# Node phase of rounds 0 and 3: two PSUM areas for the turned windows, a longer TensorE lag, and the source of the node ranks in round 0

A Trainium2 kernel in raw Bass, reviewed for correctness before it was run.

## The reference

~~~python
import numpy as np
import jax
import jax.numpy as jnp
def _softmax(x, axis=-1):
    return jax.nn.softmax(x, axis=axis)
def _gelu(x):
    return jax.nn.gelu(x, approximate=True)
def _silu(x):
    return jax.nn.silu(x)
def _sigmoid(x):
    return jax.nn.sigmoid(x)
def _layernorm(x, axis=-1, eps=1e-05):
    m = jnp.mean(x, axis=axis, keepdims=True)
    v = jnp.var(x, axis=axis, keepdims=True)
    return (x - m) / jnp.sqrt(v + eps)
def _scatter_add(tgt, idx, src, axis=0):
    return tgt.at[idx].add(src)
def _segment_sum(src, seg, n):
    return jax.ops.segment_sum(src, seg, n)
kernel_name = 'mk_gnn_preln_d2_gnn_r8_b67702'
def setup_inputs(seed: int=0):
    np.random.seed(seed)
    _w = jnp.asarray
    def _rec_inputs():
        import jax
        import jax.numpy as jnp
        _gk = jax.random.key(seed)
        x = -0.0001006 + 1 * jax.random.normal(jax.random.fold_in(_gk, 1), (12500, 96), jnp.float32)
        src = jax.random.randint(jax.random.fold_in(_gk, 2), (200000,), 0, 12500, jnp.int32)
        dst = jax.random.randint(jax.random.fold_in(_gk, 3), (200000,), 0, 12500, jnp.int32)
        _o = jnp.argsort(dst, stable=True)
        src = src[_o]
        dst = dst[_o]
        edge_attr_32 = 0.000196303 + 1.00016 * jax.random.normal(jax.random.fold_in(_gk, 12), (200000, 32), jnp.float32)
        return (x, src, dst, edge_attr_32)
    x, src, dst, edge_attr_32 = _rec_inputs()
    def _L0_gnn_setup():
        import jax, jax.numpy as jnp
        import numpy as np
        N_NODES = 6250
        N_EDGES = 100000
        D_FEAT = 96
        L = 0.5
        key = jax.random.key(seed)
        k1, k2, k3 = jax.random.split(key, 3)
        h = jax.random.normal(k1, (N_NODES, D_FEAT), dtype=jnp.float32)
        src = jax.random.randint(k2, (N_EDGES,), 0, N_NODES, dtype=jnp.int64)
        dst = jax.random.randint(k3, (N_EDGES,), 0, N_NODES, dtype=jnp.int64)
        return {'h': h, 'src': src, 'dst': dst}
    _L0_gnn_all = _L0_gnn_setup()
    _L0_gnn_in = {k: v for k, v in _L0_gnn_all.items() if k in ()}
    del _L0_gnn_all
    def _L1_gnn_setup():
        import jax, jax.numpy as jnp
        import numpy as np
        N, E = (6250, 100000)
        DIN = DOUT = 96
        DE = 32
        def _egnn_conv(x, src, dst, edge_attr, W_msg, W_edge, W_root, b):
            msg = x[src] @ W_msg + edge_attr @ W_edge
            agg = jax.ops.segment_max(msg, dst, num_segments=x.shape[0])
            agg = jnp.where(jnp.isneginf(agg), 0.0, agg)
            return agg + x @ W_root + b
        key = jax.random.key(seed)
        ks = jax.random.split(key, 10)
        rn = lambda k, sh, sc: jax.random.normal(k, sh, jnp.float32) * sc
        return {'X': rn(ks[0], (N, DIN), 1.0), 'edge_index': jax.random.randint(ks[1], (2, E), 0, N, jnp.int32), 'edge_attr': rn(ks[2], (E, DE), 1.0), 'W1_msg': rn(ks[3], (DIN, DOUT), DIN ** (-0.5)), 'W1_edge': rn(ks[4], (DE, DOUT), DE ** (-0.5)), 'W1_root': rn(ks[5], (DIN, DOUT), DIN ** (-0.5)), 'b1': jnp.zeros((DOUT,), jnp.float32), 'W2_msg': rn(ks[6], (DOUT, DOUT), DOUT ** (-0.5)), 'W2_edge': rn(ks[7], (DE, DOUT), DE ** (-0.5)), 'W2_root': rn(ks[8], (DOUT, DOUT), DOUT ** (-0.5)), 'b2': jnp.zeros((DOUT,), jnp.float32)}
    _L1_gnn_all = _L1_gnn_setup()
    _L1_gnn_in = {k: v for k, v in _L1_gnn_all.items() if k in ('W1_msg', 'W1_edge', 'W1_root', 'b1', 'W2_msg', 'W2_edge', 'W2_root', 'b2')}
    del _L1_gnn_all
    return {'x': x, 'src': src, 'dst': dst, 'edge_attr_32': edge_attr_32, 'L1_gnn_W1_msg': _L1_gnn_in['W1_msg'], 'L1_gnn_W1_edge': _L1_gnn_in['W1_edge'], 'L1_gnn_W1_root': _L1_gnn_in['W1_root'], 'L1_gnn_b1': _L1_gnn_in['b1'], 'L1_gnn_W2_msg': _L1_gnn_in['W2_msg'], 'L1_gnn_W2_edge': _L1_gnn_in['W2_edge'], 'L1_gnn_W2_root': _L1_gnn_in['W2_root'], 'L1_gnn_b2': _L1_gnn_in['b2']}
def reference(x, src, dst, edge_attr_32, L1_gnn_W1_msg, L1_gnn_W1_edge, L1_gnn_W1_root, L1_gnn_b1, L1_gnn_W2_msg, L1_gnn_W2_edge, L1_gnn_W2_root, L1_gnn_b2):
    import jax
    import jax.numpy as jnp
    def _L0_gnn_ref(h, src, dst):
        import jax, jax.numpy as jnp
        import numpy as np
        N_NODES = 6250
        N_EDGES = 100000
        D_FEAT = 96
        L = 0.5
        N = h.shape[0]
        deg = jax.ops.segment_sum(jnp.ones_like(dst, dtype=h.dtype), dst, num_segments=N)
        inv_deg = (1.0 / jnp.maximum(deg, 1.0))[:, None]
        def mean_agg(x):
            msg_sum = jax.ops.segment_sum(x[src], dst, num_segments=N)
            return msg_sum * inv_deg
        neigh1 = mean_agg(h)
        neigh2 = mean_agg(neigh1)
        return L * neigh1 + (1.0 - L) * neigh2
    def _L1_gnn_ref(X, edge_index, edge_attr, W1_msg, W1_edge, W1_root, b1, W2_msg, W2_edge, W2_root, b2):
        import jax, jax.numpy as jnp
        import numpy as np
        N, E = (6250, 100000)
        DIN = DOUT = 96
        DE = 32
        def _egnn_conv(x, src, dst, edge_attr, W_msg, W_edge, W_root, b):
            msg = x[src] @ W_msg + edge_attr @ W_edge
            agg = jax.ops.segment_max(msg, dst, num_segments=x.shape[0])
            agg = jnp.where(jnp.isneginf(agg), 0.0, agg)
            return agg + x @ W_root + b
        src, dst = (edge_index[0], edge_index[1])
        c1 = jax.nn.leaky_relu(_egnn_conv(X, src, dst, edge_attr, W1_msg, W1_edge, W1_root, b1))
        c2 = jax.nn.leaky_relu(_egnn_conv(c1, src, dst, edge_attr, W2_msg, W2_edge, W2_root, b2))
        return c2
    edge_index = jnp.stack([src, dst])
    h = jnp.maximum(_layernorm(x, axis=-1), 0.0)
    x = x + _L0_gnn_ref(h, src, dst)
    h = jnp.maximum(_layernorm(x, axis=-1), 0.0)
    x = x + _L1_gnn_ref(h, edge_index, edge_attr_32, L1_gnn_W1_msg, L1_gnn_W1_edge, L1_gnn_W1_root, L1_gnn_b1, L1_gnn_W2_msg, L1_gnn_W2_edge, L1_gnn_W2_root, L1_gnn_b2)
    return x
_drawn_inputs = setup_inputs
def setup_inputs(seed=0):
    import zlib
    import numpy as np
    out = dict(_drawn_inputs(seed))
    spreads = {'L1_gnn_b1': (0.0, 0.308), 'L1_gnn_b2': (0.0, 0.31)}
    factors = {}
    for name, (base, spread) in spreads.items():
        noise = np.random.default_rng([zlib.crc32(name.encode()), seed]).standard_normal(out[name].shape)
        drawn = base * np.exp(spread * noise) if base else spread * noise
        out[name] = jnp.asarray(drawn.astype(out[name].dtype))
    for name, factor in factors.items():
        out[name] = (out[name] * factor).astype(out[name].dtype)
    return out
~~~

## The kernel before

This version passed the check below.

Parts that the change does not touch are left out, as marked.

~~~python
from contextlib import ExitStack
import numpy as np
import concourse.bass as bass
from concourse import mybir
F32 = mybir.dt.float32
BF16 = mybir.dt.bfloat16
I32 = mybir.dt.int32
U32 = mybir.dt.uint32
ALU = mybir.AluOpType
ACT = mybir.ActivationFunctionType
AXIS = mybir.AxisListType
P = 128
N, D = 12500, 96
E, DE = 200000, 32
GRP = 4
GROUPS = -(-E // (P * GRP))
COLS = GROUPS * GRP
SLOTS = P * COLS
RING = 8
UNIT = 4
HOTS = 4
SCANS = 4
PLAN = {r: {0: (15, 2), 1: (15, 3)} for r in (0, 1)} | {r: {0: (15, 0)} for r in (2, 3)}
SWEEPS = -(-GROUPS // RING)
LAST = GROUPS - (SWEEPS - 1) * RING
W = GRP * P
WHOLE = E // P
REST = E - P * WHOLE
SIDES = {r: {e: (SWEEPS - 1) // span for e, (span, _) in PLAN[r].items()} for r in PLAN}
ASIDE = {r: {(b + 1) * PLAN[r][e][0] * RING + PLAN[r][e][1]: (e, b) for e in PLAN[r] for b in range(SIDES[r][e])} for r in PLAN}
TILES = -(-N // P)
LEFT = N - (TILES - 1) * P
CHUNK = 7
CHUNKS = TILES // CHUNK
NPAD = P * TILES
X = D + 2
WIDE = NPAD + P
BIG = float(np.finfo(np.float32).max)
EPS = 1e-5
SLOPE = 0.01
ROUNDS = 4
ARENA = 10112
BANK = 512
PREP_START = 3
PREP_ALL = 17
PREP_MAX = 21
# ... lines 47 to 52 left out
def after(q, n):
    return q >= n if known(q) else True
def pipeline(engine, body, lag):
    first = 2 + lag + (2 + lag) % 2
    pairs = (CHUNKS - first - 1) // 2
# ... lines 58 to 62 left out
    for k in range(first + 2 * pairs, CHUNKS + lag):
        body(k, k % 2)
def has(k, lag):
    return 0 <= k - lag < CHUNKS if known(k) else True
def gnn(nc, x, srcs, cur, prev, nxt, cur_r, prev_r, eat, wm1, we1, wr1, b1, wm2, we2, wr2, b2, out):
    with ExitStack() as ctx:
        def sb(name, shape, dt=F32):
            return ctx.enter_context(nc.sbuf_tensor(name, shape, dt))
        def sem(name):
            return ctx.enter_context(nc.semaphore(name))
# ... lines 73 to 75 left out
        flags = nc.dram_tensor("flags", (SLOTS,), F32).ap()
        tables = [nc.dram_tensor(f"table{r}", (NPAD, D), F32).ap() for r in range(ROUNDS)]
# ... lines 78 to 95 left out
        def carve(at, shape, dt=F32, parts=P):
            n = int(np.prod(shape[1:]))
            w = n if dt == F32 else n // 2
            v = arena[0:parts, at:at + w]
            v = v if dt == F32 else v.bitcast(dt)
            names = "abcd"[:len(shape) - 1]
            if len(names) > 1:
# ... lines 103 to 109 left out
        runT, at = carve(at, [P, SCANS, GRP, D])
        assert max(at, at2) <= ARENA
        start_b, _ = carve(0, [P, COLS], BF16)
        win_c, at = carve(0, [P, 2, CHUNK, X])
        spread_c, at = carve(at, [P, 2, CHUNK, P])
        hbuf, at = carve(at, [P, 2, CHUNK, D])
        nout, at = carve(at, [P, 2, CHUNK, D])
        hT, at = carve(at, [D + 1, 2, CHUNK * P], parts=D + 1)
        tmp, at = carve(at, [P, CHUNK, D])
        win_f, at = carve(at, [X, 2, CHUNK, P], parts=X)
        assert at <= ARENA
        scale = sb("scale", [P, TILES])
        rel_c = sb("rel_c", [P, 2, CHUNK])
        node_rel = sb("node_rel", [P, TILES])
        tile_at = sb("tile_at", [P, TILES])
        stats = sb("stats", [P, 2, CHUNK, 6])
        mv = sb("mv", [P, 2, CHUNK, 2])
        std = sb("std", [P, 2, CHUNK])
        rstd = sb("rstd", [P, 2, CHUNK])
        nbias = sb("nbias", [P, 2, CHUNK])
        eps = sb("eps", [P, 1])
        ident = sb("ident", [P, P])
        ident_b = sb("ident_b", [P, P], BF16)
        upto_b = sb("upto_b", [P, P], BF16)
        ones_b = sb("ones_b", [P, 1], BF16)
        iota_0 = sb("iota_0", [P, P])
        iota_1 = sb("iota_1", [P, P])
        iota_b = sb("iota_b", [P, P], BF16)
        wcat = sb("wcat", [D + 1, 2, 2 * D])
        we = sb("we", [P, 2, D])
        ps = ctx.enter_context(nc.psum_tensor("ps", [P, 8 * BANK], F32))
        WIN, ROWS, RUNT, COUNT = 0, 2 * BANK, 6 * BANK, 2 * BANK
        IDS = 4 * BANK
        ids = ps[:, IDS:IDS + P]
        TRANS, PROD = 2 * BANK, 4 * BANK
        SPREAD = {0: (4 * BANK, 6 * BANK), 1: (0, 0), 2: (0, 0), 3: (4 * BANK, 6 * BANK)}
        LAG_SPREAD = {0: 1, 1: 0, 2: 0, 3: 1}
        LAG_PROD = {1: 2, 2: 2}
        LAGS = {0: 1, 1: 3, 2: 3, 3: 1}
        POOL_HOTS = {0: 3, 1: 7, 2: 5, 3: 4}
        rounds, sums, maxima, projected = range(ROUNDS), (0, 1), (2, 3), (1, 2)
        s_dst, s_next, s_src, s_w = sem("dst_in"), sem("next_dst_in"), sem("src_in"), sem("weights_in")
        s_row, flag_row, s_flags = sem("dst_rows_in"), sem("flag_row_steps"), sem("flags_stored")
        s_x = sems("x_in", range(CHUNKS // 2))
        const, xpad = sem("constants_made"), sem("x_padding_made")
        pool_go, dve_go = sem("pool_goes_on"), sem("dve_goes_on")
        prep, dveinit, cleared = sem("prep_steps"), sem("dve_init"), sem("comp_cleared")
        ranked = sem("ranks_in_psum")
        tail_in = sem("tail_rows_landed")
        side_in = {(r, e): [sem(f"side_rows_landed_{r}_{e}_half{k}") for k in range(2)] for r in rounds for e in PLAN[r]}
        landed = [sem(f"rows_landed_slot{k}") for k in range(RING)]
        fe_in = sems("flags_and_edge_features_in", maxima, 2)
        ids_ready, ids_placed = sem("node_ids_in_rows"), sem("column_numbers_in_psum")
        hot_ready, picked = sems("onehots_ready", rounds), sems("window_ready", rounds)
        folded = sems("window_in_comp", rounds)
        tile_ready, counted = sem("tile_onehots_ready"), sem("segments_counted")
        count_steps = sem("count_steps")
        rows_ps, scanned = sems("rows_in_psum", maxima), sems("scanned", maxima)
        runT_ps, runT_sb = sems("running_transposed", maxima), sems("running_in_sbuf", maxima)
        wins = sems("windows_copied", rounds)
        win_ps, win_sb = sems("windows_transposed", rounds), sems("windows_in_sbuf", rounds)
        spread_1h, spread_ps = sems("spread_onehots_of_pool", rounds), sems("nodes_in_psum", rounds)
        spread_1h_dve = sems("spread_onehots_of_dve", [r for r in rounds if POOL_HOTS[r] < CHUNK])
        rel_ready, stepA = sems("node_rel_ready", rounds), sems("node_steps", rounds)
        stats_done, aggr_done, std_done = (sems(n, (0, 1)) for n in ("stats_done", "aggr_done", "std_done"))
        rstd_done, nbias_done, normed = (sems(n, (0, 1)) for n in ("rstd_done", "nbias_done", "normed"))
        ht_ps, ht_sb = sems("transposed", projected), sems("transposes_copied", projected)
        prod, root_sb = sems("products_ready", projected), sems("root_ready", projected)
        out_sb = sems("table_rows_ready", projected)
        tstored = sems("table_stored", rounds, 2)
        out_stored = sem("output_stored")
        STEPS = {0: 4, 1: 2, 2: 2, 3: 3}
        READ = {0: 3, 1: 1, 2: 1, 3: 1}
        def table_view(t, q):
            return t[bass.ds(q * (CHUNK * P), CHUNK * P), :].rearrange("(t p) d -> p t d", p=P)
        def chunk(buffer, q):
            return buffer[:, bass.ds(q * (CHUNK * D), CHUNK * D)].rearrange("p (t d) -> p t d", t=CHUNK)
        def came(r, slot):
            return 16 * sum(min(WHOLE - g * GRP, GRP) for k in range(r) for g in range(slot, GROUPS, RING) if g not in ASIDE[k])
        def sweeps(engine, r, body):
            marked = sorted({g // RING for g in ASIDE[r]})
            def passed(i):
                return {seat: sum(g // RING < i and g % RING == seat for g in ASIDE[r]) for _, seat in PLAN[r].values()}
            body(0, RING, passed(0), {})
            next_to = 1
            for at in marked + [SWEEPS - 1]:
# ... lines 196 to 198 left out
                if at >= next_to:
                    body(at, RING if at < SWEEPS - 1 else LAST, passed(at), {g % RING: ASIDE[r][g] for g in ASIDE[r] if g // RING == at})
                next_to = at + 1
        def side_rows(engine, r, e, b, p):
# ... lines 203 to 221 left out
        def numbers(engine, ap, most=NPAD):
            return nc.values_load_multi_w_load_instructions(
                ap, engines=[engine], min_val=0, max_val=most,
                skip_runtime_bounds_check_because="ranks are below the count of nodes")[1]
        block = ctx.enter_context(nc.Block())
        @block.sync
        def _(sp):
# ... lines 229 to 249 left out
            def store_table(r):
                with sp.Fori(0, CHUNKS // 2) as i:
                    for s in range(2):
                        if r == 0:
                            sp.wait_ge(stepA[0], (i * 2 + s) * STEPS[0] + READ[0])
                        else:
                            sp.wait_ge(out_sb[r], i * 2 + (s + 1))
# ... lines 257 to 296 left out
            with sp.Fori(0, CHUNKS - 1) as q:
                sp.wait_ge(stepA[3], q * STEPS[3] + STEPS[3])
                sp.dma_start(table_view(out, q), chunk(xs, q)).then_inc(out_stored, 16)
            sp.wait_ge(stepA[3], CHUNKS * STEPS[3])
            t0 = TILES - CHUNK
            sp.dma_start(out[t0 * P:(TILES - 1) * P, :].rearrange("(t p) d -> p t d", p=P),
# ... lines 303 to 306 left out
        def _(pool):
            pool.memset(ident[:], 0.0).then_inc(const, 1)
            pool.memset(ident_b[:], 0.0).then_inc(const, 1)
            pool.memset(upto_b[:], 1.0).then_inc(const, 1)
# ... lines 311 to 325 left out
            for r in range(ROUNDS):
# ... lines 327 to 329 left out
                for g in range(GROUPS):
                    if g in ASIDE[r]:
                        continue
                    if g >= RING:
                        pool.wait_ge(used, (g - RING if g - RING not in ASIDE[r] else g - 2 * RING) + 1)
                    for j in range(GRP):
                        c = g * GRP + j
# ... lines 337 to 354 left out
        def _(act):
# ... lines 356 to 382 left out
            for r in range(ROUNDS):
                def copy_running(g, slot):
# ... lines 385 to 387 left out
                    act.copy(runT[:, slot % SCANS].rearrange("p k d -> p (k d)"),
                             ps[:, RUNT + slot % 2 * BANK:RUNT + slot % 2 * BANK + GRP * D]).then_inc(runT_sb[r], 1)
                def windows(g, slot):
                    act.wait_ge(picked[r], g + 1)
                    for j, at in enumerate(numbers(act.engine, base[0:1, bass.ds(g * GRP, GRP)])):
                        if not (known(g) and g == 0 and j == 0):
                            act.wait_ge(folded[r], g * GRP + j)
                        act.copy(comp[0:D, bass.ds(at, P)], ps[0:D, WIN + slot % 2 * BANK + j * P:WIN + slot % 2 * BANK + (j + 1) * P]
                                 ).then_inc(folded[r], 1)
                def extract(i, n, seen, here):
# ... lines 398 to 403 left out
                if r:
                    act.wait_ge(win_sb[r - 1], CHUNKS)
                    act.wait_ge(stepA[r - 1], CHUNKS * STEPS[r - 1])
                    if r - 1 in projected:
                        act.wait_ge(root_sb[r - 1], CHUNKS)
                else:
                    act.wait_ge(const, 12)
                    act.wait_ge(prep, PREP_ALL)
                act.copy(ids, iota_b[:, :]).then_inc(ids_placed, 1)
                if r in sums:
                    act.wait_ge(s_src, 16)
                    side_sums(act, r, 1)
                else:
                    sweeps(act, r, extract)
                    copy_running(GROUPS - 1, LAST - 1)
                    windows(GROUPS - 2, LAST - 2)
                    windows(GROUPS - 1, LAST - 1)
                if r == 0:
                    act.wait_ge(count_steps, 4)
                ahead = 1 if r == 1 else 2
                def starts_of(k):
                    return numbers(act.engine, node_base[0:1, bass.ds(k * CHUNK, CHUNK)])
                def windows_of(k, s, starts):
                    w = X if r == 0 else D
                    if after(k, 2):
                        act.wait_ge(win_ps[r], k - 1)
                    for j, at in enumerate(starts):
                        act.copy(win_f[0:w, s, j, :], comp[0:w, bass.ds(at, P)]).then_inc(wins[r], 1)
                def stage_rel(k, s):
                    if after(k, 2):
                        act.wait_ge(spread_1h[r], (k - 1) * POOL_HOTS[r])
                        if r in spread_1h_dve:
                            act.wait_ge(spread_1h_dve[r], (k - 1) * (CHUNK - POOL_HOTS[r]))
                    act.copy(rel_c[:, s], node_rel[:, bass.ds(k * CHUNK, CHUNK)]).then_inc(rel_ready[r], 1)
                def nodes(k, s):
                    if known(k) and k == 0:
                        if r:
                            stage_rel(0, 0)
                        first = starts_of(0)
                        act.wait_ge(folded[r], COLS)
                        windows_of(0, 0, first)
                        if ahead == 2:
                            windows_of(1, 1, starts_of(1))
                    if has(k, 0):
                        act.wait_ge(win_ps[r], k + 1)
                        if after(k, 2):
                            act.wait_ge(spread_ps[r], k - 1)
                        w = X if r == 0 else D
                        act.copy(win_c[:, s, :, 0:w], ps[:, 0:CHUNK * P].rearrange("p (t c) -> p t c", c=P)[:, :, 0:w]
                                 ).then_inc(win_sb[r], 1)
                    if r in projected and has(k, LAG_PROD[r] + 1):
                        q, qs = k - LAG_PROD[r] - 1, (s + LAG_PROD[r] + 1) % 2
                        act.wait_ge(prod[r], q + 1)
                        if after(q, 2):
                            act.wait_ge(tstored[r + 1][qs], (q - qs) * 8)
                        pv = ps[:, PROD:PROD + CHUNK * 256].rearrange("p (t c) -> p t c", c=256)
                        act.copy(nout[:, qs], pv[:, :, 0:D]).then_inc(out_sb[r], 1)
                        rv = pv[:, :, D:2 * D]
                        if known(q) and q == CHUNKS - 1:
                            act.wait_ge(prod[r], CHUNKS + 1)
                            rv = ps[:, SPREAD[r][qs]:SPREAD[r][qs] + CHUNK * P].rearrange("p (t c) -> p t c", c=P)[:, :, 0:D]
                        act.copy(chunk(root, q), rv).then_inc(root_sb[r], 1)
                    if r == 1 and has(k, 1):
                        deviation(1, k - 1, 1 - s)
                    if not known(k) or k + 1 < CHUNKS:
                        if r:
                            stage_rel(k + 1, 1 - s)
                    if not known(k) or k + ahead < CHUNKS:
                        windows_of(k + ahead, (s + ahead) % 2, starts_of(k + ahead))
                    if r == 1 and has(k, 1):
                        norm(1, k - 1, 1 - s)
                pipeline(act, nodes, LAGS[r])
        @block.tensor
        def _(pe):
            pe.wait_ge(const, 12)
            pe.wait_ge(prep, PREP_START)
            for a in range(0, COLS, BANK):
                b = min(a + BANK, COLS)
                pe.matmul(ps[:, a:b], upto_b[:, :], start_b[:, a:b], start=True, stop=True)
            for a in range(0, COLS, BANK):
                b = min(a + BANK, COLS)
                m = pe.matmul(ps[0:1, 4 * BANK + a:4 * BANK + b], ones_b[:, :], start_b[:, a:b], start=True, stop=True)
            m.then_inc(ranked, 1)
            for r in range(ROUNDS):
                def gathered(g, i, j, seen, here):
# ... lines 489 to 494 left out
                    held = GRP
                    if known(g) and g == GROUPS - 1:
                        pe.wait_ge(tail_in, (r + 1) * (16 * REST))
                        held = WHOLE - g * GRP
# ... lines 499 to 501 left out
                def sum_windows(i, n, seen, here):
                    w = X if r == 0 else D
                    for j in range(n):
                        g = i * RING + j
# ... lines 506 to 516 left out
                        if r == 0:
                            pe.wait_ge(tile_ready, g + 1)
                            last = known(g) and g == GROUPS - 1
                            pe.matmul(ps[0:1, COUNT:COUNT + GRP * TILES], ones_b[:, :],
                                      tile_hot[:, j % HOTS].rearrange("p k t -> p (k t)"),
                                      start=(known(g) and g == 0), stop=last, skip_group_check=True).then_inc(counted, 1)
                def rows_of(i, g, slot, seen, here):
                    u, q = slot // UNIT, slot % UNIT
# ... lines 525 to 527 left out
                    if after(g, 2):
                        pe.wait_ge(scanned[r], g - 1)
                    at = ROWS + slot % 2 * BANK
                    pe.matmul(ps[0:D, at:at + W], we[D:P, r - 2, :], fe[D:P, u, q * W:(q + 1) * W], start=True, stop=False)
                    for k in range(GRP):
                        m = pe.matmul(ps[0:D, at + k * P:at + (k + 1) * P], got[k][:, 0:D], ident[:, :],
                                      start=False, stop=(k == GRP - 1))
                    m.then_inc(rows_ps[r], 1)
                def back(g, slot):
# ... lines 537 to 539 left out
                    for k in range(GRP):
                        at = RUNT + slot % 2 * BANK + k * D
                        m = pe.transpose(ps[:, at:at + D], run[:, slot % SCANS, k * P:(k + 1) * P], ident[0:D, 0:D])
                    m.then_inc(runT_ps[r], 1)
                def pick(g, slot):
# ... lines 545 to 548 left out
                    for k in range(GRP):
                        at = WIN + slot % 2 * BANK + k * P
                        m = pe.matmul(ps[0:D, at:at + P], runT[:, slot % SCANS, k, :], hot[:, slot % HOTS, k, :],
                                      start=True, stop=True)
                    m.then_inc(picked[r], 1)
                def max_windows(i, n, seen, here):
                    for j in range(n):
                        g = i * RING + j
                        rows_of(i, g, j, seen, here)
                        if after(g, 1):
                            back(g - 1, j - 1)
                        if after(g, 2):
                            pick(g - 2, j - 2)
                if r in sums:
                    pe.wait_ge(prep, PREP_ALL)
                    sweeps(pe, r, sum_windows)
                else:
                    if r == 2:
                        pe.wait_ge(s_w, 16 * 8)
                    sweeps(pe, r, max_windows)
                    back(GROUPS - 1, LAST - 1)
                    pick(GROUPS - 2, LAST - 2)
                    pick(GROUPS - 1, LAST - 1)
                pe.wait_ge(folded[r], COLS)
                w = X if r == 0 else D
                lag = LAG_SPREAD[r]
                def nodes(k, s):
                    if has(k, 0):
                        pe.wait_ge(wins[r], k * CHUNK + CHUNK)
                        if after(k, 1):
                            pe.wait_ge(win_sb[r], k)
                            if lag == 0:
                                pe.wait_ge(stepA[r], (k - 1) * STEPS[r] + READ[r])
                        for j in range(CHUNK):
                            m = pe.transpose(ps[:, j * P:j * P + w], win_f[0:w, s, j, :], ident[0:w, 0:w])
                        m.then_inc(win_ps[r], 1)
                    if r in projected and has(k, LAG_PROD[r]):
                        q, qs = k - LAG_PROD[r], (s + LAG_PROD[r]) % 2
                        if r == 1:
                            pe.wait_ge(normed[1], q + 1)
                        else:
                            pe.wait_ge(stepA[2], q * STEPS[2] + STEPS[2])
                        if after(q, 1):
                            pe.wait_ge(ht_sb[r], q)
                        for j in range(CHUNK):
                            m = pe.transpose(ps[0:D, TRANS + j * P:TRANS + (j + 1) * P], hbuf[:, qs, j, :], ident[:, :])
                        m.then_inc(ht_ps[r], 1)
                    if has(k, lag):
                        q, qs = k - lag, (s + lag) % 2
                        pe.wait_ge(win_sb[r], q + 1)
                        pe.wait_ge(spread_1h[r], q * POOL_HOTS[r] + POOL_HOTS[r])
                        if r in spread_1h_dve:
                            pe.wait_ge(spread_1h_dve[r], q * (CHUNK - POOL_HOTS[r]) + (CHUNK - POOL_HOTS[r]))
                        if lag and after(q, 2):
                            pe.wait_ge(stepA[r], (q - 2) * STEPS[r] + READ[r])
                        at_spread = SPREAD[r][qs]
                        for j in range(CHUNK):
                            m = pe.matmul(ps[:, at_spread + j * P:at_spread + j * P + w], spread_c[:, qs, j, :],
                                          win_c[:, qs, j, 0:w], start=True, stop=True)
                        m.then_inc(spread_ps[r], 1)
                    if r in projected and has(k, LAG_PROD[r]):
                        q, qs = k - LAG_PROD[r], (s + LAG_PROD[r]) % 2
                        pe.wait_ge(ht_sb[r], q + 1)
                        if after(q, 1):
                            pe.wait_ge(root_sb[r], q)
                        elif r == 1:
                            pe.wait_ge(s_w, 16 * 8)
                        last = known(q) and q == CHUNKS - 1
                        cols = D if last else 2 * D
                        for j in range(CHUNK):
                            m = pe.matmul(ps[:, PROD + 256 * j:PROD + 256 * j + cols], hT[:, qs, j * P:(j + 1) * P],
                                          wcat[:, r - 1, 0:cols], start=True, stop=True)
                        m.then_inc(prod[r], 1)
                        if last:
                            pe.wait_ge(stepA[r], q * STEPS[r] + READ[r])
                            at_spread = SPREAD[r][qs]
                            for j in range(CHUNK):
                                m = pe.matmul(ps[:, at_spread + j * P:at_spread + j * P + D], hT[:, qs, j * P:(j + 1) * P],
                                              wcat[:, r - 1, D:2 * D], start=True, stop=True)
                            m.then_inc(prod[r], 1)
                pipeline(pe, nodes, LAGS[r])
        @block.vector
        def _(dve):
            steps = [0]
            def step(ins):
                steps[0] += 1
                ins.then_inc(prep, 1)
                dve.wait_ge(prep, steps[0])
            dve.memset(wcat[:], 0.0).then_inc(dveinit, 1)
            dve.memset(xs[LEFT // 32 * 32:P, (TILES - 1) * D:], 0.0).then_inc(xpad, 1)
            step(dve.memset(eps[:], EPS))
            def stats_of(k, q, s):
                if after(q, 2):
                    dve.wait_ge(nbias_done[k], q - 1)
                    dve.wait_ge(std_done[k], q - 1)
                dve.sem_inc(dve_go, 1)
                for j in range(CHUNK):
                    dve.bn_stats(stats[:, s, j, :], xs[:, bass.ds(q * (CHUNK * D) + j * D, D)]
                                 ).then_inc(stats_done[k], 1)
                dve.wait_ge(stats_done[k], q * CHUNK + CHUNK)
                dve.sem_inc(dve_go, 1)
                for j in range(CHUNK):
                    dve.bn_aggr(mv[:, s, j, :], stats[:, s, j, :]).then_inc(aggr_done[k], 1)
# ... lines 652 to 659 left out
            for q in range(CHUNKS + 1):
                if q < CHUNKS:
                    if q % 2 == 0:
                        dve.wait_ge(s_x[q // 2], 32 if q == CHUNKS - 2 else 16)
                    stats_of(0, q, q % 2)
                if q:
# ... lines 666 to 671 left out
            step(dve.scalar_tensor_tensor(node1, hi_i, 1.0, startf, ALU.add, ALU.mult))
            step(dve.tensor_scalar(meta[:, 1, :], node1, 1.0, None, ALU.subtract))
            dve.wait_ge(ranked, 1)
            step(dve.tensor_copy(relf, ps[:, 0:COLS]))
            step(dve.tensor_copy(meta[:, 0, :], relf))
            incl = part[3][0:1]
            tot = ps[0:1, 4 * BANK:4 * BANK + COLS]
            dve.wait_ge(const, 12)
            step(dve.tensor_tensor_scan(incl, iota_1[0:1, 0:1].to_broadcast([1, COLS]), tot, 0.0, ALU.mult, ALU.add))
            step(dve.tensor_tensor(incl, incl, tot, ALU.subtract))
            step(dve.scalar_tensor_tensor(base[:], incl, -1.0, startf[0:1], ALU.add, ALU.add))
            step(dve.scalar_tensor_tensor(node1, cur_i, 1.0, startf, ALU.add, ALU.mult))
# ... lines 684 to 689 left out
            for r in range(ROUNDS):
# ... lines 691 to 702 left out
                def fold(g, slot):
                    w = X if r == 0 else D
                    dve.wait_ge(picked[r], g + 1)
                    for j, at in enumerate(numbers(dve.engine, base[0:1, bass.ds(g * GRP, GRP)])):
# ... lines 707 to 709 left out
                        of = WIN + slot % 2 * BANK + j * P
                        dve.tensor_tensor(win, win, ps[0:w, of:of + P], ALU.add).then_inc(folded[r], 1)
                def scan(i, g, slot):
                    if slot % UNIT == 0:
# ... lines 714 to 723 left out
                    dve.tensor_tensor_scan(run[:, slot % SCANS], fe[0:D, slot // UNIT, q * W:(q + 1) * W],
                                           ps[0:D, ROWS + slot % 2 * BANK:ROWS + slot % 2 * BANK + W], initial,
                                           ALU.min, ALU.max).then_inc(scanned[r], 1)
                def stage_ids(g, j, here):
                    if after(g, RING):
# ... lines 729 to 760 left out
                if r == 1:
# ... lines 762 to 769 left out
                    dve.tensor_scalar(row_flag, row_flag, BIG, None, ALU.mult).then_inc(flag_row, 1)
                sweeps(dve, r, add_windows if r in sums else run_maxima)
                if r == 0:
                    dve.wait_ge(counted, GROUPS)
                    count = ps[0:1, COUNT:COUNT + GRP * TILES].rearrange("p (k t) -> p t k", k=GRP)
                    dve.tensor_reduce(counts[:], count, AXIS.X, ALU.add).then_inc(count_steps, 1)
                    dve.wait_ge(count_steps, 1)
                    dve.tensor_tensor_scan(base_f[:], iota_1[0:1, 0:1].to_broadcast([1, TILES]), counts[:], 0.0,
                                           ALU.mult, ALU.add).then_inc(count_steps, 1)
                    dve.wait_ge(count_steps, 2)
                    dve.tensor_tensor(base_f[:], base_f[:], counts[:], ALU.subtract).then_inc(count_steps, 1)
                    dve.wait_ge(count_steps, 3)
                    dve.tensor_copy(node_base[:], base_f[:]).then_inc(count_steps, 1)
                dve.wait_ge(folded[r], COLS)
                lag = LAG_SPREAD[r]
                if r in projected:
                    dve.memset(hT[D:D + 1], 1.0).then_inc(dve_go, 1)
                def spread_of(k, s):
                    dve.wait_ge(rel_ready[r], k + 1)
                    if after(k, 2):
                        dve.wait_ge(spread_ps[r], k - 1)
                    for j in range(POOL_HOTS[r], CHUNK):
                        dve.tensor_scalar(spread_c[:, s, j, :], iota_1[:, :], rel_c[:, s, j:j + 1],
                                          None, ALU.is_equal).then_inc(spread_1h_dve[r], 1)
                def nodes(k, s):
                    if r == 0 and has(k, 0):
                        dve.wait_ge(win_sb[0], k + 1)
                        if after(k, 2):
                            dve.wait_ge(spread_1h[0], (k - 1) * POOL_HOTS[0])
                            dve.wait_ge(spread_1h_dve[0], (k - 1) * (CHUNK - POOL_HOTS[0]))
                        at = bass.ds(k * CHUNK, CHUNK)
                        dve.tensor_tensor(rel_c[:, s], win_c[:, s, :, D + 1], tile_at[:, at],
                                          ALU.subtract).then_inc(rel_ready[0], 1)
                        dve.tensor_tensor(node_rel[:, at], win_c[:, s, :, D + 1], tile_at[:, at],
                                          ALU.subtract).then_inc(dve_go, 1)
                    if r in projected and has(k, LAG_PROD[r]):
                        q, qs = k - LAG_PROD[r], (s + LAG_PROD[r]) % 2
                        dve.wait_ge(ht_ps[r], q + 1)
                        if after(q, 2):
                            dve.wait_ge(prod[r], q - 1)
                        dve.tensor_copy(hT[0:D, qs, :], ps[0:D, TRANS:TRANS + CHUNK * P]).then_inc(ht_sb[r], 1)
                    if r == 1 and has(k, 1):
                        invert(1, k - 1, 1 - s)
                    if r in spread_1h_dve:
                        if lag == 0:
                            if known(k) and k == 0:
                                spread_of(0, 0)
                            if not known(k) or k + 1 < CHUNKS:
                                spread_of(k + 1, 1 - s)
                        elif has(k, 0):
                            spread_of(k, s)
                    if not has(k, lag):
                        return
                    q, qs = k - lag, (s + lag) % 2
                    n = STEPS[r]
                    def a(ins, done):
                        ins.then_inc(stepA[r], 1)
                        if done < n:
                            dve.wait_ge(stepA[r], q * n + done)
                    dve.wait_ge(spread_ps[r], q + 1)
                    sv = ps[:, SPREAD[r][qs]:SPREAD[r][qs] + CHUNK * P].rearrange("p (t c) -> p t c", c=P)
                    agg, here = sv[:, :, 0:D], chunk(xs, q)
                    at = bass.ds(q * CHUNK, CHUNK)
                    by = scale[:, at].unsqueeze(2).to_broadcast([P, CHUNK, D])
                    if after(q, 1):
                        dve.wait_ge(stepA[r], q * n)
                    if r == 0:
                        a(dve.tensor_scalar(scale[:, at], sv[:, :, D], 1.0, None, ALU.max), 1)
                        dve.sem_inc(dve_go, 1)
                        a(dve.reciprocal(scale[:, at], scale[:, at]), 2)
                        if after(q, 2):
                            dve.wait_ge(tstored[1][qs], (q - qs) * 8)
                        a(dve.tensor_tensor(nout[:, qs], agg, by, ALU.mult), 3)
                        a(dve.scalar_tensor_tensor(here, nout[:, qs], 0.5, here, ALU.mult, ALU.add), 4)
                    elif r == 1:
                        a(dve.tensor_tensor(tmp[:], agg, by, ALU.mult), 1)
                        a(dve.scalar_tensor_tensor(here, tmp[:], 0.5, here, ALU.mult, ALU.add), 2)
                        dve.wait_ge(stepA[1], q * n + n)
                        stats_of(1, q, qs)
                    else:
                        if not after(q, 1):
                            dve.wait_ge(root_sb[r - 1], CHUNKS)
                        a(dve.tensor_tensor(tmp[:], agg, chunk(root, q), ALU.add), 1)
                        if r == 2 and after(q, 2):
                            dve.wait_ge(ht_ps[2], q - 1)
                        a(dve.scalar_tensor_tensor(hbuf[:, qs], tmp[:], SLOPE, tmp[:], ALU.mult, ALU.max), 2)
                        if r == 3:
                            a(dve.tensor_tensor(here, here, hbuf[:, qs], ALU.add), 3)
                pipeline(dve, nodes, LAGS[r])
_INS = ["x", "srcs", "cur", "prev", "nxt", "cur_r", "prev_r", "eat", "W1_msg", "W1_edge", "W1_root", "b1",
        "W2_msg", "W2_edge", "W2_root", "b2"]
def kernel(x, src, dst, edge_attr_32, L1_gnn_W1_msg, L1_gnn_W1_edge, L1_gnn_W1_root, L1_gnn_b1,
# ... lines 862 to 876 left out
    for name, value in zip(_INS, values):
        a = np.ascontiguousarray(value)
        arrays[f"in_{name}"] = a
        args.append(nc.dram_tensor(f"in_{name}", a.shape, mybir.dt.from_np(a.dtype), kind="ExternalInput").ap())
    args.append(nc.dram_tensor("out_0", (N, D), F32, kind="ExternalOutput").ap())
# ... lines 882 to 885 left out
~~~

## The change

In the node phase of rounds 0 and 3, the transposes of one chunk should no longer wait until ScalarE has emptied the previous chunk from PSUM. The transposes therefore alternate between banks 0–1 and banks 2–3 (`TURNED`), and TensorE runs its spread matmuls two chunks behind its transposes (`PE_LAG`). In round 0 VectorE takes the rank column straight from the transposed windows in PSUM instead of from ScalarE's SBUF copy, so the one-hots can start earlier. A new semaphore, `rel_kept`, tells TensorE when VectorE has finished reading.

~~~diff
--- before.py
+++ after.py
@@ -142,8 +142,10 @@
         IDS = 4 * BANK
         ids = ps[:, IDS:IDS + P]
         TRANS, PROD = 2 * BANK, 4 * BANK
         SPREAD = {0: (4 * BANK, 6 * BANK), 1: (0, 0), 2: (0, 0), 3: (4 * BANK, 6 * BANK)}
+        TURNED = {r: ((0, 2 * BANK) if r in (0, 3) else (0, 0)) for r in range(ROUNDS)}
+        PE_LAG = {0: 2, 1: 0, 2: 0, 3: 2}
         LAG_SPREAD = {0: 1, 1: 0, 2: 0, 3: 1}
         LAG_PROD = {1: 2, 2: 2}
         LAGS = {0: 1, 1: 3, 2: 3, 3: 1}
         POOL_HOTS = {0: 3, 1: 7, 2: 5, 3: 4}
@@ -169,8 +171,9 @@
         wins = sems("windows_copied", rounds)
         win_ps, win_sb = sems("windows_transposed", rounds), sems("windows_in_sbuf", rounds)
         spread_1h, spread_ps = sems("spread_onehots_of_pool", rounds), sems("nodes_in_psum", rounds)
         spread_1h_dve = sems("spread_onehots_of_dve", [r for r in rounds if POOL_HOTS[r] < CHUNK])
+        rel_kept = sem("node_rel_kept")
         rel_ready, stepA = sems("node_rel_ready", rounds), sems("node_steps", rounds)
         stats_done, aggr_done, std_done = (sems(n, (0, 1)) for n in ("stats_done", "aggr_done", "std_done"))
         rstd_done, nbias_done, normed = (sems(n, (0, 1)) for n in ("rstd_done", "nbias_done", "normed"))
         ht_ps, ht_sb = sems("transposed", projected), sems("transposes_copied", projected)
@@ -448,9 +451,9 @@
                         act.wait_ge(win_ps[r], k + 1)
                         if after(k, 2):
                             act.wait_ge(spread_ps[r], k - 1)
                         w = X if r == 0 else D
-                        act.copy(win_c[:, s, :, 0:w], ps[:, 0:CHUNK * P].rearrange("p (t c) -> p t c", c=P)[:, :, 0:w]
+                        act.copy(win_c[:, s, :, 0:w], ps[:, TURNED[r][s]:TURNED[r][s] + CHUNK * P].rearrange("p (t c) -> p t c", c=P)[:, :, 0:w]
                                  ).then_inc(win_sb[r], 1)
                     if r in projected and has(k, LAG_PROD[r] + 1):
                         q, qs = k - LAG_PROD[r] - 1, (s + LAG_PROD[r] + 1) % 2
                         act.wait_ge(prod[r], q + 1)
@@ -570,18 +573,22 @@
                     pick(GROUPS - 2, LAST - 2)
                     pick(GROUPS - 1, LAST - 1)
                 pe.wait_ge(folded[r], COLS)
                 w = X if r == 0 else D
-                lag = LAG_SPREAD[r]
+                lag = PE_LAG[r]
                 def nodes(k, s):
                     if has(k, 0):
                         pe.wait_ge(wins[r], k * CHUNK + CHUNK)
-                        if after(k, 1):
+                        if lag == 0 and after(k, 1):
                             pe.wait_ge(win_sb[r], k)
-                            if lag == 0:
-                                pe.wait_ge(stepA[r], (k - 1) * STEPS[r] + READ[r])
+                            pe.wait_ge(stepA[r], (k - 1) * STEPS[r] + READ[r])
+                        elif lag and after(k, 2):
+                            pe.wait_ge(win_sb[r], k - 1)
+                            if r == 0:
+                                pe.wait_ge(rel_kept, k - 1)
                         for j in range(CHUNK):
-                            m = pe.transpose(ps[:, j * P:j * P + w], win_f[0:w, s, j, :], ident[0:w, 0:w])
+                            at = TURNED[r][s] + j * P
+                            m = pe.transpose(ps[:, at:at + w], win_f[0:w, s, j, :], ident[0:w, 0:w])
                         m.then_inc(win_ps[r], 1)
                     if r in projected and has(k, LAG_PROD[r]):
                         q, qs = k - LAG_PROD[r], (s + LAG_PROD[r]) % 2
                         if r == 1:
@@ -625,9 +632,9 @@
                             for j in range(CHUNK):
                                 m = pe.matmul(ps[:, at_spread + j * P:at_spread + j * P + D], hT[:, qs, j * P:(j + 1) * P],
                                               wcat[:, r - 1, D:2 * D], start=True, stop=True)
                             m.then_inc(prod[r], 1)
-                pipeline(pe, nodes, LAGS[r])
+                pipeline(pe, nodes, max(LAGS[r], PE_LAG[r]))
         @block.vector
         def _(dve):
             steps = [0]
             def step(ins):
@@ -792,17 +799,18 @@
                         dve.tensor_scalar(spread_c[:, s, j, :], iota_1[:, :], rel_c[:, s, j:j + 1],
                                           None, ALU.is_equal).then_inc(spread_1h_dve[r], 1)
                 def nodes(k, s):
                     if r == 0 and has(k, 0):
-                        dve.wait_ge(win_sb[0], k + 1)
+                        dve.wait_ge(win_ps[0], k + 1)
+                        ranked_ids = ps[:, TURNED[0][s]:TURNED[0][s] + CHUNK * P].rearrange("p (t c) -> p t c", c=P)[:, :, D + 1]
                         if after(k, 2):
                             dve.wait_ge(spread_1h[0], (k - 1) * POOL_HOTS[0])
                             dve.wait_ge(spread_1h_dve[0], (k - 1) * (CHUNK - POOL_HOTS[0]))
                         at = bass.ds(k * CHUNK, CHUNK)
-                        dve.tensor_tensor(rel_c[:, s], win_c[:, s, :, D + 1], tile_at[:, at],
+                        dve.tensor_tensor(rel_c[:, s], ranked_ids, tile_at[:, at],
                                           ALU.subtract).then_inc(rel_ready[0], 1)
-                        dve.tensor_tensor(node_rel[:, at], win_c[:, s, :, D + 1], tile_at[:, at],
-                                          ALU.subtract).then_inc(dve_go, 1)
+                        dve.tensor_tensor(node_rel[:, at], ranked_ids, tile_at[:, at],
+                                          ALU.subtract).then_inc(rel_kept, 1)
                     if r in projected and has(k, LAG_PROD[r]):
                         q, qs = k - LAG_PROD[r], (s + LAG_PROD[r]) % 2
                         dve.wait_ge(ht_ps[r], q + 1)
                         if after(q, 2):
~~~

## The check

The check is the build for the chip, then a run in the instruction-level simulator with its race detector on. The run must end, and the outputs must be finite and agree with the reference within bounds. The ways it can end:

A. it passes
B. a data race: two accesses to the same memory (SBUF, PSUM or DRAM) that nothing orders, a PSUM bank conflict among them
C. a semaphore race: a wait that different increments can meet, or an increment or clear that is not ordered with a wait and can change what the wait sees
D. deadlock or hang: instructions wait on each other for ever, whether the build finds the cycle, the simulator stops, or the run times out
E. NaN or inf turns up in an output or on the way
F. wrong values: finite, but they differ from the reference by more than the check allows
G. a read of memory that was never written or still holds another tile's data, or an access out of bounds
H. the build refuses the kernel: no space, an operand or instruction that the hardware rules do not allow, or a check of the builder such as low-precision accumulation
I. the chip stops the program with an error

## The review, before the run

**PSUM, turned windows, round 0 (least trusted).** Chunk k lies at `TURNED[0][s]`: columns 0–895 (banks 0 and 1) or 1024–1919 (banks 2 and 3).
- It has two readers. ScalarE does `act.copy(win_c[:, s, :, 0:w], ps[:, TURNED[r][s]:...])` after `act.wait_ge(win_ps[r], k + 1)`. VectorE does two `tensor_tensor` reads of `ranked_ids` after `dve.wait_ge(win_ps[0], k + 1)`.
- Both are released by the same increment, and nothing orders one against the other. Before the change, VectorE waited for `win_sb[0]` and read `win_c` in SBUF, so ScalarE was the only reader of these banks.
- For k = 0 both read banks 0 and 1 on all 128 partitions. VectorE's other waits concern one-hots of chunk k-2, and ScalarE's concern `spread_ps` of chunk k-2. Neither separates the two reads.
- The Trainium skill's page "PSUM — Partial Sum Buffer" counts two engines on one bank and quadrant as a collision, ScalarE-read against VectorE-read included.
- In the code shown, no other bank is open to both engines at once. `PROD` is read by ScalarE only, `TRANS` by VectorE only, and `SPREAD` in rounds 0 and 3 by VectorE only.
- Plain read/read is harmless to the values. The open question is whether the detector applies the bank rule to two reads.

**Reuse of the turned area.** At k ≥ 2 TensorE waits `win_sb >= k - 1` and, in round 0, `rel_kept >= k - 1`. Both mean chunk k-2 has been read. `rel_kept` rides on the second VectorE read, so the first is covered by in-order completion. The earlier code relies on the same property: `root_sb` covers the `nout` copy. Safe.

**Bank 2 against the counts.** `COUNT = 2 * BANK` is read by `tensor_reduce` in round 0, and chunk 1 now transposes into bank 2. TensorE needs `wins`, which ScalarE raises only after `act.wait_ge(count_steps, 4)`. Safe.

**Banks 2 and 3 against `ROWS` in round 3.** `folded[3] >= COLS` follows the last `picked`, which follows the running-maximum transposes and hence the scans. Safe.

**Entry to round 1.** Spread of chunk 13 waits `win_sb >= 14` and the VectorE one-hots of chunk 13. Those come after VectorE's rank reads. Banks 0–3 are then free.

**Trip counts.** CHUNKS is 14. With lag 2, `first` is 4 and `pairs` is 4, and the tail runs k = 12..15. That gives transposes 0..13 and spreads 0..13. `qs = (s + 2) % 2` matches the parity of q = k-2. VectorE's last wait, `spread_ps >= 14`, is met at TensorE's k = 15.

**Deadlock.** VectorE at k waits for spread k-1, which TensorE issues at k+1 after transposing chunk k+1.
- That transpose needs windows of k+1 and `win_sb >= k`, both from ScalarE trip k-1, and `rel_kept >= k` from VectorE trip k-1.
- The spread also needs the one-hots of k-1 and `stepA` of chunk k-3, both earlier.
- In round 3, `stage_rel(k + 1)` needs the one-hots of k-1, which need spread k-3 from TensorE trip k-1. No cycle.

**Other buffers.** `win_f[s]` is refilled after `win_ps`. `win_c[s]` is refilled after `spread_ps >= k - 1`, and VectorE no longer reads it. `rel_c` and `spread_c` keep their waits. The spread banks keep the `(q - 2)` wait on `stepA`.

**Semaphores.** `rel_kept` has one incrementer and reaches 14. No visible wait uses `dve_go`, so the 14 increments it loses do not matter. The total is roughly 135.

**Operands, values, uninitialised reads.** There is one PSUM input and one SBUF input. Column D+1 = 97 lies inside the 98 written columns. Each transpose stays inside one bank. The data are fp32 as before, so the numbers should not change. Rounds 1 and 2 keep their old waits through `lag == 0`.

Everything closes except the pair of readers on one bank.

Chances: A 38, B 54, C 1, D 3, E 0.5, F 1, G 1, H 1, I 0.5.

Forecast: B.

## The result

The version failed with a data race.

~~~text
PsumBankConflict: PSUM bank conflict (core 0): Activation READ(ps) and the earlier DVE READ(ps) both use PSUM bank 0, partitions 0-31, and nothing orders them: the earlier instruction is DVE instruction #2990 and engine Activation is only synchronized with DVE instructions through #2988. Two engines may not access one 2048-byte PSUM bank within the same 32-partition quadrant at the same time, reads included and whether or not their bytes overlap (here partitions 0-127 on DVE and 0-127 on Activation): the bank is one single-ported RAM per partition and the hardware does not arbitrate. On trn2 the NEFF runs to completion and NRT reports TRAINIUM_NC_ERROR_TYPE_PSUM_COLLISION (NRT_EXEC_COMPLETED_WITH_ERR, code 1004), a colliding read can return corrupted data and a colliding Activation or DVE write is mostly dropped; measured for every pairing of a PE write, an Activation read or write and a DVE read or write in one block, clean across quadrants and across banks. Order the two with a semaphore wait, or put them on different banks. (neuron-cc's scheduler fences such pairs, in a pass concourse does not run; Tile serializes the accesses to each PSUM bank.)
Prior Instruction I-70004 : DVE TensorTensor out=[dt.float32@node_rel_set:[[98, 128], [1, 7]]] in=[dt.float32@ps_set+97:[[4096, 128], [128, 7]], dt.float32@tile_at_set:[[98, 128], [1, 7]]] op=AluOpType.subtract  update:S[node_rel_kept]++1
Current Instruction I-46030 : ACT TensorCopy wait:S[windows_transposed_0]>=1 out=[dt.float32@arena_set:[[10112, 128], [1, 686]]] in=[dt.float32@ps_set:[[4096, 128], [128, 7], [1, 98]]]  update:S[windows_in_sbuf_0]++1
~~~

## The repair

A later version passed the same check. Against the failing version:

~~~diff
--- before.py
+++ after.py
@@ -166,19 +166,18 @@
         folded = sems("window_in_comp", rounds)
         tile_ready, counted = sem("tile_onehots_ready"), sem("segments_counted")
         count_steps = sem("count_steps")
         rows_ps, scanned = sems("rows_in_psum", maxima), sems("scanned", maxima)
         runT_ps, runT_sb = sems("running_transposed", maxima), sems("running_in_sbuf", maxima)
         wins = sems("windows_copied", rounds)
         win_ps, win_sb = sems("windows_transposed", rounds), sems("windows_in_sbuf", rounds)
         spread_1h, spread_ps = sems("spread_onehots_of_pool", rounds), sems("nodes_in_psum", rounds)
         spread_1h_dve = sems("spread_onehots_of_dve", [r for r in rounds if POOL_HOTS[r] < CHUNK])
-        rel_kept = sem("node_rel_kept")
         rel_ready, stepA = sems("node_rel_ready", rounds), sems("node_steps", rounds)
         stats_done, aggr_done, std_done = (sems(n, (0, 1)) for n in ("stats_done", "aggr_done", "std_done"))
         rstd_done, nbias_done, normed = (sems(n, (0, 1)) for n in ("rstd_done", "nbias_done", "normed"))
         ht_ps, ht_sb = sems("transposed", projected), sems("transposes_copied", projected)
         prod, root_sb = sems("products_ready", projected), sems("root_ready", projected)
         out_sb = sems("table_rows_ready", projected)
         tstored = sems("table_stored", rounds, 2)
         out_stored = sem("output_stored")
         STEPS = {0: 4, 1: 2, 2: 2, 3: 3}
@@ -577,20 +576,18 @@
                 lag = PE_LAG[r]
                 def nodes(k, s):
                     if has(k, 0):
                         pe.wait_ge(wins[r], k * CHUNK + CHUNK)
                         if lag == 0 and after(k, 1):
                             pe.wait_ge(win_sb[r], k)
                             pe.wait_ge(stepA[r], (k - 1) * STEPS[r] + READ[r])
                         elif lag and after(k, 2):
                             pe.wait_ge(win_sb[r], k - 1)
-                            if r == 0:
-                                pe.wait_ge(rel_kept, k - 1)
                         for j in range(CHUNK):
                             at = TURNED[r][s] + j * P
                             m = pe.transpose(ps[:, at:at + w], win_f[0:w, s, j, :], ident[0:w, 0:w])
                         m.then_inc(win_ps[r], 1)
                     if r in projected and has(k, LAG_PROD[r]):
                         q, qs = k - LAG_PROD[r], (s + LAG_PROD[r]) % 2
                         if r == 1:
                             pe.wait_ge(normed[1], q + 1)
                         else:
@@ -794,28 +791,27 @@
                 def spread_of(k, s):
                     dve.wait_ge(rel_ready[r], k + 1)
                     if after(k, 2):
                         dve.wait_ge(spread_ps[r], k - 1)
                     for j in range(POOL_HOTS[r], CHUNK):
                         dve.tensor_scalar(spread_c[:, s, j, :], iota_1[:, :], rel_c[:, s, j:j + 1],
                                           None, ALU.is_equal).then_inc(spread_1h_dve[r], 1)
                 def nodes(k, s):
                     if r == 0 and has(k, 0):
-                        dve.wait_ge(win_ps[0], k + 1)
-                        ranked_ids = ps[:, TURNED[0][s]:TURNED[0][s] + CHUNK * P].rearrange("p (t c) -> p t c", c=P)[:, :, D + 1]
+                        dve.wait_ge(win_sb[0], k + 1)
                         if after(k, 2):
                             dve.wait_ge(spread_1h[0], (k - 1) * POOL_HOTS[0])
                             dve.wait_ge(spread_1h_dve[0], (k - 1) * (CHUNK - POOL_HOTS[0]))
                         at = bass.ds(k * CHUNK, CHUNK)
-                        dve.tensor_tensor(rel_c[:, s], ranked_ids, tile_at[:, at],
+                        dve.tensor_tensor(rel_c[:, s], win_c[:, s, :, D + 1], tile_at[:, at],
                                           ALU.subtract).then_inc(rel_ready[0], 1)
-                        dve.tensor_tensor(node_rel[:, at], ranked_ids, tile_at[:, at],
-                                          ALU.subtract).then_inc(rel_kept, 1)
+                        dve.tensor_tensor(node_rel[:, at], win_c[:, s, :, D + 1], tile_at[:, at],
+                                          ALU.subtract).then_inc(dve_go, 1)
                     if r in projected and has(k, LAG_PROD[r]):
                         q, qs = k - LAG_PROD[r], (s + LAG_PROD[r]) % 2
                         dve.wait_ge(ht_ps[r], q + 1)
                         if after(q, 2):
                             dve.wait_ge(prod[r], q - 1)
                         dve.tensor_copy(hT[0:D, qs, :], ps[0:D, TRANS:TRANS + CHUNK * P]).then_inc(ht_sb[r], 1)
                     if r == 1 and has(k, 1):
                         invert(1, k - 1, 1 - s)
                     if r in spread_1h_dve:
~~~

## Which parts matter

Each of these was run through the same check:

- only the part of the repair at lines 586 to 587 (from `if r == 0:`) of the failing version: failed with a data race, as before
- only the part of the repair at lines 809 to 812 (from `dve.tensor_tensor(rel_c[:, s], ranked_ids, tile_at[:, at],`) of the failing version: failed with a data race ("RaceCondition: Single-core race (core 0) / WRITE(arena) without proper synchronization with prior op READ(arena) which is DVE instruction #2990, but this WRITE is only synchronized with DVE instructions through #2988. / Prior Instruction I-70004 : DVE TensorTensor out=[dt.float32@node_rel_set:[[98, 128], [1, 7]]] in=[dt.float32@arena_set+97:[[10112, 128], [98, 7]], dt.float32@tile_at_set:[[98, 128], [1, 7]]] op=AluOpType.subtract  update:S[dve_goes_on]++1")
- the repair without its part at lines 175 to 175 (from `rel_kept = sem("node_rel_kept")`) of the failing version: passed the check
- the repair without its part at lines 803 to 804 (from `dve.wait_ge(win_ps[0], k + 1)`) of the failing version: failed with a data race ("RaceCondition: Single-core race (core 0) / WRITE(arena) without proper synchronization with prior op READ(arena) which is DVE instruction #2990, but this WRITE is only synchronized with DVE instructions through #2988. / Prior Instruction I-69998 : DVE TensorTensor out=[dt.float32@node_rel_set:[[98, 128], [1, 7]]] in=[dt.float32@arena_set+97:[[10112, 128], [98, 7]], dt.float32@tile_at_set:[[98, 128], [1, 7]]] op=AluOpType.subtract  update:S[dve_goes_on]++1")

## Why

**The fault.** In round 0 the change gives the turned windows in PSUM a second reader and does not order it against the first.

TensorE transposes chunk k into `TURNED[0][s]` and raises `win_ps[0]`. ScalarE waits `act.wait_ge(win_ps[r], k + 1)` and copies those columns into `win_c`. VectorE now waits `dve.wait_ge(win_ps[0], k + 1)` and reads `ranked_ids` from the same columns twice, once for `rel_c` and once for `node_rel`. One increment releases both engines, and neither waits for the other.

**How the message comes about.** The ScalarE instruction waits `S[windows_transposed_0]>=1`, so k + 1 = 1 and the chunk is 0. The VectorE instruction reads `ps` at +97, which is `TURNED[0][0]` = 0 plus D + 1 = 97. It writes `node_rel` from column 0, so it is chunk 0 too.

Seven blocks of 128 columns span 0–895, which is banks 0 and 1 on all 128 partitions. The tool reports bank 0, partitions 0–31.

ScalarE at k = 0 still has `windows_of(0, ...)` and `windows_of(1, ...)` to do before its copy, while VectorE needs only the first of them to have been transposed. In the simulator VectorE read first. ScalarE was ordered after VectorE only through #2988, and the `node_rel` read is #2990.

By the code the same pair is unordered for every chunk of round 0. Only chunk 0 was reported.

**What `rel_kept` did.** It orders VectorE's reads of chunk k-2 before TensorE overwrites them with chunk k. It says nothing to ScalarE within one chunk.

**The repair.** It restores `dve.wait_ge(win_sb[0], k + 1)` and reads `win_c[:, s, :, D + 1]` in SBUF. ScalarE is again the only engine that reads the turned windows from PSUM, and VectorE reads after ScalarE's copy. This cures the fault, at the price of giving up the early rank read.

The runs of parts bear this out:
- Moving only the reads to `win_c` (lines 809 to 812) removes the bank conflict but fails with a race on `arena`. VectorE still starts on `win_ps`, so it reads `win_c` with nothing ordering it against ScalarE's write. That partial version also leaves TensorE's `rel_kept` wait with no incrementer; the race came first.
- The repair without the wait (lines 803 to 804) fails with the same kind of race. The `win_sb` wait is therefore needed.
- Removing only TensorE's `rel_kept` wait (lines 586 to 587) fails as before. Those lines are not the cause. They have to go once the increment moves to `dve_go`, or TensorE would wait for ever at k = 2 (no run reached that point).
- Keeping the unused `rel_kept` declaration passes, so line 175 is only tidying.

The two areas in `TURNED` and the longer `PE_LAG` stay in the passing version and are not at fault.

**Not settled.** No run keeps the PSUM reads and changes only the wait to `win_sb[0]`. By the code that would also order the pair: VectorE follows ScalarE's copy, and ScalarE's next copy from those banks follows `rel_kept` through TensorE and `win_ps`. It is not run.

## On a chip

A collision is to be expected if the two reads overlap in time: the Trainium skill's page "PSUM — Partial Sum Buffer" reports that a ScalarE read and a VectorE read of one bank and quadrant raised the collision error in every measured run, with status 1004 and mostly wrong data for the colliding readers. Nothing shown tells whether they overlap here; at chunk 0 ScalarE still copies more windows before its read, which may keep them apart.

## The review in hindsight

The review named the cause and chose the right letter. The deciding step was "Both are released by the same increment, and nothing orders one against the other", followed by a check that the other waits on both engines concern chunk k-2 or one-hots and separate nothing at k = 0. It also saw that the old version had only ScalarE reading these banks.

One step is wrong: "Plain read/read is harmless to the values." The PSUM page it had just relied on says colliding readers mostly get wrong data, the ScalarE-read with VectorE-read pair included. The 38 given to A rested on whether the detector applies the bank rule to two reads. The page does not describe the detector; the message shows that it does, "reads included".

The sweep "no other bank is open to both engines at once" is also argued only in part. In rounds 1 and 2 `SPREAD` is (0, 0), so banks 0 and 1 are read by ScalarE as turned windows and by VectorE as spread results. The code orders them through TensorE, by `win_sb[r]` before the spread and `stepA[r]` before the next transposes, and the review did not say so.

## What to carry to other kernels

When a second engine is given a PSUM tile to read, order it against the first reader as well as against the writer. Two unordered reads of one bank and quadrant by different engines count as a conflict, and two waits on the same producer's semaphore do not order the waiters. A semaphore that protects the tile from being overwritten does not supply that order. When a read is moved to a copy, move its wait to the semaphore of the copy too: the reads moved without the wait still failed here.
